# A change to a kernel

A Trainium2 kernel in raw Bass. Each change is traced through the code before it is run; then its result is given, and at the end why.

## The inputs

From the reference program:

~~~python
kernel_name = 'mk_recurrent_d2_jaxref_r4_d43df7'
~~~

The reference program's inputs, by name, type and shape:

~~~text
L0_attn_x: float32 [4, 2048, 256]
L0_attn_Wk: float32 [256, 256]
L0_attn_Wv: float32 [256, 256]
L0_attn_Wr: float32 [256, 256]
L0_attn_Wo: float32 [256, 256]
L0_attn_time_decay: float32 [256]
L0_attn_time_first: float32 [256]
L0_attn_mix_k: float32 [1, 1, 256]
L0_attn_mix_v: float32 [1, 1, 256]
L0_attn_mix_r: float32 [1, 1, 256]
L0_ffn_W1: float32 [256, 1024]
L0_ffn_b1: float32 [1024]
L0_ffn_W2: float32 [1024, 256]
L0_ffn_b2: float32 [256]
L1_attn_W_DQ: float32 [256, 64]
L1_attn_W_UQ: float32 [64, 256]
L1_attn_W_QR: float32 [64, 128]
L1_attn_W_DKV: float32 [256, 64]
L1_attn_W_UK: float32 [64, 256]
L1_attn_W_UV: float32 [64, 256]
L1_attn_W_KR: float32 [256, 8]
L1_attn_W_O: float32 [256, 256]
L1_ffn_W_r: float32 [256, 256]
L1_ffn_W_k: float32 [256, 256]
L1_ffn_W_v: float32 [256, 256]
L1_ffn_mu_r: float32 [256]
L1_ffn_mu_k: float32 [256]
~~~

## The kernel

This version passes the check below. Parts that the changes do not touch are left out, as marked.

~~~python
from contextlib import ExitStack
import numpy as np
import concourse.bass as bass
import concourse.mybir as mybir
F32 = mybir.dt.float32
F16 = mybir.dt.float16
I32 = mybir.dt.int32
ALU = mybir.AluOpType
ACT = mybir.ActivationFunctionType
P = 128
BATCH, SEQ, DIM = 4, 2048, 256
TOKENS = BATCH * SEQ
KT = DIM // P
CH = 512
NCH = TOKENS // CH
CPB = SEQ // CH
TPC = CH // P
# ... lines 18 to 20 left out
HEADS, D_H, D_R, LATENT = 16, 16, 8, 64
D_QK = D_H + D_R
GH = 4
GROUPS = HEADS // GH
VW = 32
# ... lines 26 to 36 left out
def layer0(nc, a, x1_d):
    with ExitStack() as ctx:
        def sb(name, shape, dt=F32):
            return ctx.enter_context(nc.sbuf_tensor(name, shape, dt))
        def sem(name):
            return ctx.enter_context(nc.semaphore(name))
        RING = MT
        X = CPB
        ident = sb("a_ident", [P, P])
# ... lines 46 to 107 left out
        ps_b = ctx.enter_context(nc.psum_tensor("a_ps1", [P, 2, CH], F32))
        ps_c = ctx.enter_context(nc.psum_tensor("a_ps2", [P, 2, CH], F32))
        ps_t = ctx.enter_context(nc.psum_tensor("a_ps3", [P, 2, CH], F32))
# ... lines 111 to 171 left out
        def chunks(eng, body):
            with eng.Fori(0, BATCH - 1) as b:
                for c in range(CPB):
                    body(b, c, CPB)
            for c in range(CPB):
                body(BATCH - 1, c, CPB - 1 - c)
        def count(b, c):
            return b * CPB + c
        with nc.Block() as block:
            @block.sync
            def _(sp):
# ... lines 183 to 185 left out
                for i, name in enumerate(("WrT", "WkT", "WvT")):
                    sp.dma_start(raw_rkv[i], a[name].rearrange("(k p) d -> p k d", p=P)).then_inc(rkv_loaded, 16)
                sp.dma_start(ident[:], a["ident"]).then_inc(small_loaded, 16)
# ... lines 189 to 268 left out
            def _(act):
# ... lines 270 to 288 left out
                def xn_of(n, c):
                    s = c % 2
                    if c % CPB == 0:
# ... lines 292 to 322 left out
                def reciprocal(n):
                    act.wait_ge(den_done, n + 1)
                    nc.scalar.activation(out_den[:], out_den[:], ACT.Ln).then_inc(rden_done, 1)
                    act.wait_ge(rden_done, 2 * n + 1)
                    nc.scalar.activation(out_den[:], out_den[:], ACT.Exp, scale=-1.0).then_inc(rden_done, 1)
                def chunk(n, c, following):
# ... lines 329 to 332 left out
                    for m in range(MT):
                        if m in (0, 1, 3):
                            exponential(n, (0, 1, 3).index(m))
# ... lines 336 to 358 left out
                reciprocal(0)
                mixed_high(1)
                def body(b, c, left):
# ... lines 362 to 364 left out
                    if left >= 1:
                        chunk(n + 1, c + 1, left >= 2)
                        reciprocal(n + 1)
# ... lines 368 to 371 left out
            def _(dve):
                for counts_from_one in (bonus_done, rwkv_done, gate_in_done, prod_done):
                    dve.sem_inc(counts_from_one, 1)
                def layernorm(n, c, turn):
                    dve.wait_ge(x_loaded[c % X], 16 * (turn + 1))
# ... lines 377 to 403 left out
                def old_states(n, c):
                    dve.wait_ge(num_done, n + 1)
                    if c % CPB == 0:
# ... lines 407 to 455 left out
                def scales(group, steps):
                    nc.vector.tensor_scalar(power[:, group].bitcast(I32), bound[:, group].bitcast(I32), 0x7F800000, None,
                                            ALU.bitwise_and).then_inc(bound_done, 1)
                    dve.wait_ge(bound_done, steps + 1)
                    nc.vector.reciprocal(scale[:, group], power[:, group]).then_inc(bound_done, 1)
                    dve.wait_ge(bound_done, steps + 2)
                    nc.vector.tensor_scalar(scale[:, group], scale[:, group], F16_TARGET, None, ALU.mult).then_inc(scale_done, 1)
# ... lines 463 to 524 left out
                def body(b, c, left):
# ... lines 526 to 554 left out
                    dve.wait_ge(x1_stored[c % 2], 16 * (b * (CPB // 2) + c // 2) + 16)
# ... lines 556 to 558 left out
            def _(pe):
                pe.sem_inc(out_done, 1)
                def products(ps, pairs, first=True, last=True):
                    steps = [(l[h], r[g]) for l, r in pairs for h, g in ((0, 0), (0, 1), (1, 0))]
                    for i, (l, r) in enumerate(steps):
                        mm = nc.tensor.matmul(ps, l, r, start=(first and i == 0), stop=(last and i == len(steps) - 1))
                    return mm
                def halves(t, *at):
                    return [t[(slice(None), h) + at] for h in range(2)]
                def transposes(n):
                    pe.wait_ge(xhat_done, TPC * n + TPC)
                    for k in range(KT):
                        for j in range(TPC):
                            last = nc.tensor.transpose(ps_t[:, k, j * P:(j + 1) * P], xhat[:, j, k * P:(k + 1) * P], ident[:])
                    last.then_inc(xt_done, 1)
                def project(ps, w, i):
                    for m in range(KT):
                        last = products(ps[:, m, :], [(halves(w, k, slice(m * P, (m + 1) * P)),
                                                       [mixed_half[:, i, h, k, :] for h in range(2)]) for k in range(KT)])
                    return last
# ... lines 579 to 598 left out
                def ffn(n):
                    pe.wait_ge(dist_done, n + 1)
                    for m in range(MT):
                        pe.wait_ge(hid_low, MT * n + m + 1 + RING)
                        for j in range(TPC):
                            mm = products(ps_ffn[:, j, :], [(halves(hid_half, m, slice(j * P, (j + 1) * P)), halves(w_2, m))],
                                          first=(m == 0 and j % 2 == 0), last=(m == MT - 1 and j % 2 == 1))
                    mm.then_inc(ffn_done, 1)
# ... lines 607 to 621 left out
                def body(b, c, left):
# ... lines 623 to 635 left out
                    for j in range(TPC):
                        for k in range(KT):
                            mm = nc.tensor.matmul(ps_out[:, j, :], rwkv[:, k, j * P:(j + 1) * P], w_o[:, k, :],
                                                  start=(k == 0), stop=(k == KT - 1))
                    mm.then_inc(out_done, 1)
# ... lines 641 to 643 left out
def scratch(nc):
    def dram(name, shape, dt=F32):
        return nc.dram_tensor(name, shape, dt, kind="Internal").ap()
    return {
# ... lines 648 to 652 left out
        "v": dram("v_d", [TOKENS, HEADS * VW]),
        "gate": dram("gate_d", [TOKENS, DIM]),
        "attn": dram("attn_d", [TOKENS, DIM]),
    }
STORES = 8
def layer1_projections(nc, a, d, score_scale, first):
    with ExitStack() as ctx:
        def sb(name, shape, dt=F32):
            return ctx.enter_context(nc.sbuf_tensor(name, shape, dt))
        def sem(name):
            return ctx.enter_context(nc.semaphore(name))
        QW = DIM + 2 * HEADS * D_R
        XS = CPB
        x = sb("b_x", [P, XS, TPC, DIM])
        ident = sb("b_ident", [P, P])
# ... lines 668 to 675 left out
        raw_kr = sb("b_rawkr", [P, KT, VW + D_R])
# ... lines 677 to 683 left out
        w_kr = sb("b_wkr", [P, 2, KT, VW + D_R], F16)
# ... lines 685 to 723 left out
        val = sb("b_val", [P, 2, TPC, HEADS, VW])
# ... lines 725 to 727 left out
        ps_b = ctx.enter_context(nc.psum_tensor("b_ps1", [P, 2, CH], F32))
        ps_c = ctx.enter_context(nc.psum_tensor("b_ps2", [P, 2, CH], F32))
        ps_t = ctx.enter_context(nc.psum_tensor("b_ps3", [P, 2, CH], F32))
# ... lines 731 to 737 left out
        stored = [sem(f"b_stored{i}") for i in range(2)]
# ... lines 739 to 799 left out
        def chunks(eng, body):
            with eng.Fori(0, BATCH - 1) as b:
                for c in range(CPB):
                    body(b, c, CPB)
            for c in range(CPB):
                body(BATCH - 1, c, CPB - 1 - c)
        def count(b, c):
            return b * CPB + c
        def turns(b, c):
            return b * (CPB // 2) + c // 2
        with nc.Block() as block:
            @block.sync
            def _(sp):
                for s in range(2):
                    sp.sem_inc(stored[s], 16)
                sp.dma_start(x[:, 0], x_v3[0]).then_inc(x_loaded[0], 16)
                sp.dma_start(mixes[:], a["mixes1"].rearrange("p (m k) -> p m k", m=2)).then_inc(small_loaded, 16)
                sp.dma_start(ident[:], a["ident"]).then_inc(small_loaded, 16)
# ... lines 818 to 823 left out
                def store(b, c):
                    n, s, t = count(b, c), c % 2, slice(c * CH, (c + 1) * CH)
                    sp.wait_ge(qc_low, n + 1)
                    for h in range(2):
                        sp.dma_start(d["qc"][b, h, :, t].rearrange("(m p) t -> p m t", p=P), qc[:, s, h]).then_inc(stored[s], 16)
                    sp.wait_ge(kr_low, n + 1 + 1)
                    sp.dma_start(d["kr"][b, :, :, t].rearrange("h p t -> p h t"), kr[:, s]).then_inc(stored[s], 16)
                    sp.wait_ge(kc_low, n + 1)
                    for h in range(2):
                        sp.dma_start(d["kc"][b, h, :, t].rearrange("(m p) t -> p m t", p=P), kc[:, s, h]).then_inc(stored[s], 16)
                    sp.wait_ge(qr_low, n + 1)
                    sp.dma_start(d["qr"][b, :, :, t].rearrange("h p t -> p h t"), qr[:, s]).then_inc(stored[s], 16)
                    sp.wait_ge(val_done, n + 1 + 1)
                    sp.dma_start(val_v3[n], val[:, s].rearrange("p j h e -> p j (h e)")).then_inc(stored[s], 16)
                    sp.wait_ge(gate_done, n + 1 + 1)
                    sp.dma_start(gate_v3[n], gate[:, s]).then_inc(stored[s], 16)
                def body(b, c, left):
# ... lines 841 to 845 left out
                    if left == CPB - 1:
                        for s in range(2):
                            sp.wait_ge(stored[s], 16 * STORES * CPB // 2 + 16)
                        load_group(sp, d, first, 0, 0)
                chunks(sp, body)
                for s in range(2):
                    sp.wait_ge(stored[s], 16 * STORES * NCH // 2 + 16)
            @block.gpsimd
            def _(pool):
# ... lines 855 to 881 left out
                for s in range(2):
                    pool.memset(val[:, s, :, :, D_H:D_H + 1], 1.0).then_inc(consts_set, 1)
# ... lines 884 to 887 left out
                def body(b, c, left):
# ... lines 889 to 903 left out
                    pool.wait_ge(stored[s], 16 * STORES * turns(b, c) + 16)
# ... lines 905 to 907 left out
            def _(act):
# ... lines 909 to 925 left out
                def xn_of(n, c):
                    s = c % 2
                    if c % CPB == 0:
# ... lines 929 to 952 left out
                def latents_high(n):
                    for i, f in enumerate((c_factor, ckv_factor)):
# ... lines 955 to 957 left out
                def body(b, c, left):
# ... lines 959 to 961 left out
                    act.wait_ge(stored[s], 16 * STORES * turns(b, c) + 16)
# ... lines 963 to 976 left out
                    nc.scalar.activation(val[:, s, :, :, 0:D_H].rearrange("p j h e -> p (j h) e"),
                                         ps_a[:].rearrange("p a (h e) -> p (a h) e", e=D_H), ACT.Copy, scale=v_factor).then_inc(val_done, 1)
# ... lines 979 to 985 left out
            def _(dve):
                dve.sem_inc(gate_in_done, 1)
                def layernorm(n, c, turn):
                    dve.wait_ge(x_loaded[c % XS], 16 * (turn + 1))
# ... lines 990 to 1021 left out
                for i, (t, column) in enumerate(normed):
# ... lines 1023 to 1046 left out
                nc.vector.reciprocal(scale[:], power[:]).then_inc(bound_done, 1)
# ... lines 1048 to 1062 left out
                for j, (w, halves, i) in enumerate(parts):
# ... lines 1064 to 1069 left out
                def body(b, c, left):
                    n, s, t = count(b, c), c % 2, slice(c * CH, (c + 1) * CH)
                    low = slice(LATENT, 2 * LATENT)
                    for i, column in enumerate((DQ, DKV)):
# ... lines 1074 to 1078 left out
                    for t_k, rows, table in ((k_cos, slice(0, D_R), cos), (k_sin, slice(VW, VW + D_R), sin)):
# ... lines 1080 to 1084 left out
                    for i, (t_q, table) in enumerate(((q_cos, cos), (q_sin, sin))):
# ... lines 1086 to 1109 left out
            def _(pe):
# ... lines 1111 to 1113 left out
                def transposes(n):
                    pe.wait_ge(xhat_done, TPC * n + TPC)
                    for k in range(KT):
                        for j in range(TPC):
                            last = nc.tensor.transpose(ps_t[:, k, j * P:(j + 1) * P], xhat[:, j, k * P:(k + 1) * P], ident[:])
                    last.then_inc(xt_done, 1)
                def products(ps, pairs, terms=((0, 0), (0, 1), (1, 0))):
                    steps = [(l(h), r(g)) for l, r in pairs for h, g in terms]
                    for i, (l, r) in enumerate(steps):
                        mm = nc.tensor.matmul(ps, l, r, start=(i == 0), stop=(i == len(steps) - 1))
                    return mm
                def channels(ps, w, t, columns):
                    return products(ps, [(lambda h, k=k: w[:, h, k, columns], lambda h, k=k: t[:, h, k, :]) for k in range(KT)])
                def tokens(ps, t, w, j):
                    return products(ps, [(lambda h, k=k: t[:, h, k, j * P:(j + 1) * P], lambda h, k=k: w[:, h, k, :]) for k in range(KT)])
                pe.wait_ge(small_loaded, 32)
                transposes(0)
                pe.wait_ge(roots_done, 1)
                pe.wait_ge(w_low, len(parts))
                pe.wait_ge(late_loaded, 48)
                def body(b, c, left):
                    n, s = count(b, c), c % 2
                    pe.wait_ge(val_done, n + 1)
                    pe.wait_ge(xn_low, n + 1)
                    for i, columns in enumerate((LEFT, RIGHT)):
                        channels(ps_a[:, i, :], w_c, xn_half, columns).then_inc(lat_mm, 1)
                    channels(ps_t[0:VW + D_R, 0, :], w_kr, xn_half, slice(None)).then_inc(kr_mm, 1)
                    pe.wait_ge(sig_done, n + 1)
                    pe.wait_ge(xk_low, n + 1)
                    for m in range(KT):
                        mm = channels(ps_b[:, m, :], w_k, xk_half, slice(m * P, (m + 1) * P))
                    mm.then_inc(k_mm, 1)
                    pe.wait_ge(gate_in_done, n + 1)
                    pe.wait_ge(lat_low, 2 * n + 2)
                    both = ((0, 0), (1, 0))
                    for m in range(KT):
                        mm = products(ps_c[:, m, :], [(lambda h: w_q[:, h, m * P:(m + 1) * P], lambda h: lat[:, 0])], both)
                    mm.then_inc(qc_mm, 1)
                    for m in range(2):
                        products(ps_a[:, m, :], [(lambda h: w_q[:, h, DIM + m * P:DIM + (m + 1) * P], lambda h: lat[:, 0])],
                                 both).then_inc(qr_mm, 1)
                    if left >= 1:
                        pe.wait_ge(kr_parts, 2 * n + 2)
                        transposes(n + 1)
                    pe.wait_ge(relu_done, n + 1)
                    pe.wait_ge(xr_low, n + 1)
                    for j in range(TPC):
                        if j == TPC // 2:
                            pe.wait_ge(qc_low, n + 1)
                            for m in range(KT):
                                mm = products(ps_c[:, m, :], [(lambda h: w_uk[:, h, m * P:(m + 1) * P], lambda h: lat[:, 1])], both)
                            mm.then_inc(kc_mm, 1)
                        mm = tokens(ps_r[:, j, :], xr_half, w_r, j)
                    mm.then_inc(r_mm, 1)
                    pe.wait_ge(qr_parts, 3 * n + 2)
                    for j in range(TPC):
                        mm = products(ps_val[:, j, :], [(lambda h: lat[:, 1, j * P:(j + 1) * P], lambda h: w_uv[:, h])], ((0, 0), (0, 1)))
                    mm.then_inc(val_mm, 1)
                    pe.wait_ge(kc_low, n + 1)
                    pe.wait_ge(act_done, n + 1)
                    for j in range(TPC):
                        for k in range(KT):
                            mm = nc.tensor.matmul(ps_kv[:, j, :], act_k[:, k, j * P:(j + 1) * P], w_v[:, k, :],
                                                  start=(k == 0), stop=(k == KT - 1))
                    mm.then_inc(kv_mm, 1)
                chunks(pe, body)
class Operands:
    LOADS = 17
    def __init__(self, ctx, nc, slot):
        self.q = ctx.enter_context(nc.sbuf_tensor(f"c_q{slot}", [KROWS, GH, SEQ], F16))
        self.k = ctx.enter_context(nc.sbuf_tensor(f"c_k{slot}", [KROWS, GH, SEQ], F16))
        self.v = ctx.enter_context(nc.sbuf_tensor(f"c_v{slot}", [P, KEYT, GH * VW], F32))
        self.loaded = ctx.enter_context(nc.semaphore(f"c_loaded{slot}"))
def load_group(sp, d, into, b, g):
    at = 0
    for hq, hk in ((0, 0), (0, 1), (1, 0), (1, 1)):
        for t, name, half in ((into.q, "q", hq), (into.k, "k", hk)):
            src = d[name + "c"][b, half].rearrange("(g h r) t -> g r h t", g=GROUPS, h=GH)[g]
            sp.dma_start(t[at:at + D_H], src).then_inc(into.loaded, 16)
            if name == "q":
                src = d["qr"][b, half].rearrange("(g h r) t -> g r h t", g=GROUPS, h=GH)[g]
            else:
                src = d["kr"][b, half].rearrange("r (o t) -> r o t", o=1).to_broadcast([D_R, GH, SEQ])
            sp.dma_start(t[at + D_H:at + D_QK], src).then_inc(into.loaded, 16)
        at += D_QK
    src = d["v"].rearrange("(b m p) (g e) -> b g p m e", b=BATCH, p=P, g=GROUPS)[b, g]
    sp.dma_start(into.v[:], src).then_inc(into.loaded, 16)
# ... lines 1201 to 1211 stand in the diff
    PAIRS = BATCH * GROUPS // 2
    HALF = GH // 2
    NBUF, NPROB = 3, 4
    bufs = [h % NBUF for h in range(2 * N)]
    if bufs[-1] == 0:
        bufs[-2], bufs[-1] = bufs[-1], bufs[-2]
    before = []
    for h in range(2 * N):
        back = [g for g in range(h - 2 * N, h) if bufs[g] == bufs[h]]
        before.append(back[-1])
    diags = [i for i, (s, c, kt) in enumerate(steps) if kt >= TPC * c]
    def offset(i):
        _, c, kt = steps[i]
        return max(0, kt - TPC * c) * P
    with ExitStack() as ctx:
        def sb(name, shape, dt=F32):
            return ctx.enter_context(nc.sbuf_tensor(name, shape, dt))
        def sem(name):
            return ctx.enter_context(nc.semaphore(name))
        slots = (first, Operands(ctx, nc, 1))
        probs = sb("c_probs", [P, NPROB, GH, CH])
        causal = sb("c_causal", [P, HALF, P])
        o_t = sb("c_ot", [P, 2, CH])
        recip = sb("c_recip", [P, 2, TPC, GH])
        attn = sb("c_attn", [P, 2, TPC, GH, D_H])
        ps_s = ctx.enter_context(nc.psum_tensor("c_ps_s", [P, NBUF, HALF, CH], F32))
        ps_o = ctx.enter_context(nc.psum_tensor("c_ps_o", [P, 2, CH], F32))
        ps_tok = ps_o[:].rearrange("p a (j h e) -> p a j h e", j=TPC, h=GH)
        causal_set = sem("c_causal_set")
        stored = [sem(f"c_stored{i}") for i in range(2)]
        qk_done = sem("c_qk_done")
        exp_done = sem("c_exp_done")
        clip_done = sem("c_clip_done")
        mask_done = sem("c_mask_done")
        pv_done = sem("c_pv_done")
        ot_done = sem("c_ot_done")
        tok_done = sem("c_tok_done")
        recip_done = sem("c_recip_done")
        norm_done = sem("c_norm_done")
        def pairs(eng, body):
            with eng.Fori(0, PAIRS - 1) as i:
                body(i, False)
            body(PAIRS - 1, True)
        attn_v = d["attn"].rearrange("(b c j p) (g e) -> b c g p j e", c=CPB, j=TPC, p=P, g=GROUPS)
        with nc.Block() as block:
            @block.sync
            def _(sp):
                for s in range(2):
                    sp.sem_inc(stored[s], 16)
                sp.dma_start(ahead.ident[:], a["ident"]).then_inc(ahead.ident_loaded, 16)
                load_group(sp, d, slots[1], 0, 1)
                for n in range(NCH):
                    sp.dma_start(ahead.gate[:, n], token_view(d["gate"])[n]).then_inc(ahead.rest_loaded, 16)
                sp.dma_start(ahead.w_o[:], a["W_O"].rearrange("(k p) n -> p k n", p=P)).then_inc(ahead.rest_loaded, 16)
# ... lines 1266 to 1275 stand in the diff
                    if last:
                        for s in range(2):
                            sp.wait_ge(stored[s], 16 * (GROUPS * CPB // 2) + 16)
                        for n in range(ahead.SLOTS):
                            sp.dma_start(ahead.attn[:, n], token_view(d["attn"])[n]).then_inc(ahead.attn_loaded[n], 16)
                pairs(sp, body)
                for s in range(2):
                    sp.wait_ge(stored[s], 16 * BATCH * GROUPS * CPB // 2 + 16)
            @block.scalar
            def _(act):
                act.sem_inc(exp_done, NBUF)
                unscale = act.alloc_register("c_unscale")
                act.load(unscale, score_scale[0:1, 0:1].bitcast(I32))
                def body(i, last):
                    for st in range(N):
                        o = offset(st)
                        for h in range(2):
                            hs = 2 * st + h
                            if h == 0:
                                act.wait_ge(pv_done, N * i + st + 1)
                            act.wait_ge(qk_done, 2 * N * i + hs + 1)
                            nc.scalar.activation(probs[:, st % NPROB, h * HALF:(h + 1) * HALF, o:CH], ps_s[:, bufs[hs], :, o:CH],
                                                 ACT.Exp, scale=unscale).then_inc(exp_done, 1)
                pairs(act, body)
            @block.vector
            def _(dve):
# ... lines 1302 to 1315 stand in the diff
                    o = offset(st)
                    for h in range(2):
                        hs = 2 * st + h
                        dve.wait_ge(exp_done, 2 * N * i + hs + 1 + NBUF)
                        tile = probs[:, st % NPROB, h * HALF:(h + 1) * HALF, o:CH]
                        nc.vector.tensor_scalar(tile, tile, P_MAX, P_MIN, ALU.min, ALU.max).then_inc(clip_done, 1)
                for st in range(AHEAD):
                    clip(0, st)
                for st in range(LEAD):
                    clip(0, st + AHEAD)
                def body(i, last):
                    todo = {}
                    for e, st in enumerate(ends):
                        todo.setdefault(st, []).append((rows_out, e))
                        todo.setdefault(st + 3, []).append((normalise, e))
                    for st in range(LEAD, N + LEAD):
                        if st + AHEAD < N:
                            clip(i, st + AHEAD)
                        elif not last:
                            clip(i + 1, st + AHEAD - N)
                        for task, e in todo.get(st, []):
                            task(i, e)
                pairs(dve, body)
            @block.gpsimd
            def _(pool):
                pool.memset(causal[:], 1.0).then_inc(causal_set, 1)
                pool.wait_ge(causal_set, 1)
                pool.affine_select(out=causal[:], in_=causal[:], compare_op=ALU.is_ge, fill=0.0, base=0,
                                   pattern=[[0, HALF], [1, P]], channel_multiplier=-1).then_inc(causal_set, 1)
                pool.wait_ge(causal_set, 2)
                def body(i, last):
                    for st in diags:
                        o = offset(st)
                        for h in range(2):
                            pool.wait_ge(clip_done, 2 * N * i + 2 * st + h + 1)
                            tile = probs[:, st % NPROB, h * HALF:(h + 1) * HALF, o:o + P]
                            nc.gpsimd.tensor_tensor(tile, tile, causal[:], ALU.mult).then_inc(mask_done, 1)
                pairs(pool, body)
            @block.tensor
            def _(pe):
                pe.sem_inc(pv_done, NPROB)
                pe.wait_ge(ahead.ident_loaded, 16)
# ... lines 1358 to 1364 stand in the diff
                        pe.wait_ge(exp_done, 2 * N * i + before[hs] + 1 + NBUF)
                        for j in range(HALF):
                            mm = nc.tensor.matmul(ps_s[:, bufs[hs], j, o:CH], slots[s].k[:, h * HALF + j, kt * P:(kt + 1) * P],
                                                  slots[s].q[:, h * HALF + j, c * CH + o:(c + 1) * CH], start=True, stop=True)
                        mm.then_inc(qk_done, 1)
# ... lines 1370 to 1391 stand in the diff
                for st in range(LEAD):
                    scores(0, st + AHEAD)
                    values(0, st)
                def body(i, last):
                    todo = {}
                    for e, st in enumerate(ends):
                        todo.setdefault(st + 2, []).append(e)
                    for st in range(LEAD, N + LEAD):
                        if st + AHEAD < N:
                            scores(i, st + AHEAD)
                        elif not last:
                            scores(i + 1, st + AHEAD - N)
                        if st < N:
                            values(i, st)
                        elif not last:
                            values(i + 1, st - N)
                        for e in todo.get(st, []):
                            tokens(i, e)
                pairs(pe, body)
class Ahead:
    SLOTS = 4
    def __init__(self, ctx, nc):
        def sb(name, shape):
            return ctx.enter_context(nc.sbuf_tensor(name, shape, F32))
        def sem(name):
            return ctx.enter_context(nc.semaphore(name))
        self.ident = sb("d_ident", [P, P])
        self.w_o = sb("d_wo", [P, KT, DIM])
        self.gate = sb("d_gate", [P, NCH, TPC, DIM])
        self.attn = sb("d_attn", [P, self.SLOTS, TPC, DIM])
        self.ident_loaded = sem("d_ident_loaded")
        self.rest_loaded = sem("d_rest_loaded")
        self.attn_loaded = [sem(f"d_attn_loaded{i}") for i in range(self.SLOTS)]
def layer1_output(nc, d, ahead, out):
    with ExitStack() as ctx:
        def sb(name, shape, dt=F32):
            return ctx.enter_context(nc.sbuf_tensor(name, shape, dt))
        def sem(name):
            return ctx.enter_context(nc.semaphore(name))
        SLOTS = ahead.SLOTS
        ident, w_o, gate, attn, attn_loaded = ahead.ident, ahead.w_o, ahead.gate, ahead.attn, ahead.attn_loaded
        x1 = sb("d_x1", [P, SLOTS, TPC, DIM])
        attn_t = sb("d_attn_t", [P, 2, KT, CH])
        prod = sb("d_prod", [P, SLOTS, TPC, DIM])
        ps_t = ctx.enter_context(nc.psum_tensor("d_ps_t", [P, 2, KT, CH], F32))
        ps_o = ctx.enter_context(nc.psum_tensor("d_ps_o", [P, 2, TPC, DIM], F32))
        x1_loaded = [sem(f"d_x1_loaded{i}") for i in range(SLOTS)]
        stored = [sem(f"d_stored{i}") for i in range(SLOTS)]
        t_mm = sem("d_t_mm")
        t_done = sem("d_t_done")
        out_mm = sem("d_out_mm")
        prod_done = sem("d_prod_done")
        sum_done = sem("d_sum_done")
        attn_v, x1_v, out_v = token_view(d["attn"]), token_view(d["x1"]), token_view(out)
        ROUNDS = NCH // SLOTS
        def rounds(eng, body):
            with eng.Fori(0, ROUNDS - 1) as i:
                body(i, False)
            body(ROUNDS - 1, True)
        with nc.Block() as block:
            @block.sync
            def _(sp):
                for s in range(SLOTS):
                    sp.sem_inc(stored[s], 16)
                def load_x1(n, s):
                    sp.dma_start(x1[:, s], x1_v[n]).then_inc(x1_loaded[s], 16)
                for s in range(SLOTS):
                    load_x1(s, s)
                def body(i, last):
                    for s in range(SLOTS):
                        n = SLOTS * i + s
                        sp.wait_ge(sum_done, n + 1)
                        sp.dma_start(out_v[n], prod[:, s]).then_inc(stored[s], 16)
                        if not last:
                            sp.dma_start(attn[:, s], attn_v[n + SLOTS]).then_inc(attn_loaded[s], 16)
                            load_x1(n + SLOTS, s)
                rounds(sp, body)
                for s in range(SLOTS):
                    sp.wait_ge(stored[s], 16 * ROUNDS + 16)
            @block.tensor
            def _(pe):
                pe.sem_inc(out_mm, 2)
                pe.wait_ge(ahead.rest_loaded, 16 * NCH + 16)
                def transposes(i, s):
                    pe.wait_ge(attn_loaded[s], 16 * i + 16)
                    for k in range(KT):
                        for j in range(TPC):
                            mm = nc.tensor.transpose(ps_t[:, s % 2, k, j * P:(j + 1) * P], attn[:, s, j, k * P:(k + 1) * P], ident[:])
                    mm.then_inc(t_mm, 1)
                def product(i, s):
# ... lines 1482 to 1484 left out
                    for j in range(TPC):
                        for k in range(KT):
                            mm = nc.tensor.matmul(ps_o[:, s % 2, j, :], attn_t[:, s % 2, k, j * P:(j + 1) * P], w_o[:, k, :],
                                                  start=(k == 0), stop=(k == KT - 1))
                    mm.then_inc(out_mm, 1)
                transposes(0, 0)
                def body(i, last):
                    for s in range(SLOTS):
                        if s + 1 < SLOTS:
                            transposes(i, s + 1)
                        elif not last:
# ... lines 1496 to 1499 left out
            def _(act):
                def body(i, last):
# ... lines 1502 to 1508 left out
            def _(dve):
                dve.sem_inc(prod_done, 2)
                dve.wait_ge(ahead.rest_loaded, 16 * NCH + 16)
                def body(i, last):
                    for s in range(SLOTS):
# ... lines 1514 to 1516 left out
                        dve.wait_ge(stored[s], 16 * i + 16)
                        nc.vector.tensor_tensor(prod[:, s], ps_o[:, s % 2], gate[:, n], ALU.mult).then_inc(prod_done, 1)
# ... lines 1519 to 1521 left out
def build(nc, a, out):
    d = scratch(nc)
    layer0(nc, a, d["x1"])
    with ExitStack() as ctx:
# ... lines 1526 to 1528 left out
        ahead = Ahead(ctx, nc)
        attention(nc, a, d, score_scale, first, ahead)
        layer1_output(nc, d, ahead, out)
# ... lines 1532 to 1538 left out
def layout(inputs):
# ... lines 1540 to 1544 left out
    arrays = {
        "x": np.reshape(i["L0_attn_x"], (TOKENS, DIM)),
        "ident": np.eye(P, dtype=np.float32),
# ... lines 1548 to 1552 left out
        "Wkr": np.concatenate([w_kr] * (VW // D_R) + [swap(w_kr)], axis=1),
# ... lines 1554 to 1572 left out
~~~

## The check

Each version is built for the chip and then run in the instruction-level simulator with its race detector on. The run must end, and the outputs must be finite and agree with the reference within bounds. A version can fail by a data race, a semaphore race, a deadlock, NaN or inf, wrong values, a read of memory that it has not written, or a refusal by the build. The simulator fills memory that was never written with NaN and refuses most reads of bytes that still belong to an earlier tile.

## Change 1, to the kernel above

~~~diff
--- before.py
+++ after.py
@@ -1201,11 +1201,20 @@
 def token_view(t):
     return t.rearrange("(n j p) c -> n p j c", j=TPC, p=P)
 def attention(nc, a, d, score_scale, first, ahead):
-    tiles = [[kt for j in range(TPC) for kt in [TPC * c + j] + [c * j + f for f in range(c)]] for c in range(CPB)]
-    steps = [(s, c, kt) for s in range(2) for c in range(CPB) for kt in tiles[c]]
+    tiles = [[(c, kt) for j in range(TPC) for kt in [TPC * c + j] + [c * j + f for f in range(c)]] for c in range(CPB)]
+    every = CPB - 1
+    last = [step for j in range(TPC) for step in tiles[-1][every * j:every * (j + 1)] + [tiles[0][j]]] + tiles[-1][every * TPC:]
+    group = [step for c in range(1, CPB - 1) for step in tiles[c]] + last
+    steps = [(s, c, kt) for s in range(2) for c, kt in group]
     N = len(steps)
-    starts = [i for i, (s, c, kt) in enumerate(steps) if kt == tiles[c][0]]
-    ends = [i for i, (s, c, kt) in enumerate(steps) if kt == tiles[c][-1]]
+    starts = [i for i, (s, c, kt) in enumerate(steps) if (c, kt) == tiles[c][0]]
+    ends = [i for i, (s, c, kt) in enumerate(steps) if (c, kt) == tiles[c][-1]]
+    chunk_of = [steps[i][:2] for i in ends]
+    turn = {steps[i][:2]: n % 2 for n, i in enumerate(starts)}
+    turn.update({(1, c): 1 - turn[0, c] for c in range(CPB)})
+    held = [turn[key] for key in chunk_of]
+    holder = [max(f for f in range(e - len(ends), e) if held[f] == held[e] and ends[f] - (N if f < 0 else 0) < starts_at)
+              for e, starts_at in ((e, next(i for i in starts if steps[i][:2] == chunk_of[e])) for e in range(len(ends)))]
     AHEAD = 3
     LEAD = 3
     NC = len(ends)
@@ -1266,10 +1275,9 @@
                 def body(i, last):
                     for s in range(2):
                         b, g = (i * 2 + s) // GROUPS, (i * 2 + s) % GROUPS
-                        for c in range(CPB):
-                            e = s * CPB + c
+                        for e in range(s * CPB, (s + 1) * CPB):
                             sp.wait_ge(norm_done, NC * i + e + 1 + 2)
-                            sp.dma_start(attn_v[b, c, g], attn[:, c % 2].rearrange("p j h e -> p j (h e)")).then_inc(stored[c % 2], 16)
+                            sp.dma_start(attn_v[b, chunk_of[e][1], g], attn[:, e % 2].rearrange("p j h e -> p j (h e)")).then_inc(stored[e % 2], 16)
                         if not last:
                             sp.wait_ge(pv_done, N * i + (s + 1) * N // 2 + NPROB)
                             load_group(sp, d, slots[s], ((i + 1) * 2 + s) // GROUPS, ((i + 1) * 2 + s) % GROUPS)
@@ -1302,14 +1310,14 @@
                 dve.sem_inc(norm_done, 2)
                 def rows_out(i, e):
                     dve.wait_ge(pv_done, N * i + ends[e] + 1 + NPROB)
-                    nc.vector.tensor_copy(o_t[:, e % 2, :], ps_o[:, e % 2, :]).then_inc(ot_done, 1)
+                    nc.vector.tensor_copy(o_t[:, e % 2, :], ps_o[:, held[e], :]).then_inc(ot_done, 1)
                 def normalise(i, e):
                     a = e % 2
                     dve.wait_ge(tok_done, NC * i + e + 1)
-                    nc.vector.reciprocal(recip[:, a], ps_tok[:, a, :, :, D_H]).then_inc(recip_done, 1)
+                    nc.vector.reciprocal(recip[:, a], ps_tok[:, held[e], :, :, D_H]).then_inc(recip_done, 1)
                     dve.wait_ge(stored[a], 16 * (NC // 2 * i + e // 2) + 16)
                     dve.wait_ge(recip_done, NC * i + e + 1)
-                    nc.vector.tensor_tensor(attn[:, a], ps_tok[:, a, :, :, 0:D_H],
+                    nc.vector.tensor_tensor(attn[:, a], ps_tok[:, held[e], :, :, 0:D_H],
                                             recip[:, a].rearrange("p j (h o) -> p j h o", o=1).to_broadcast([P, TPC, GH, D_H]),
                                             ALU.mult).then_inc(norm_done, 1)
                 def clip(i, st):
@@ -1358,7 +1366,7 @@
                 def scores(i, st):
                     s, c, kt = steps[st]
                     o = offset(st)
-                    if st in starts and c == 0:
+                    if (c, kt) == group[0]:
                         pe.wait_ge(slots[s].loaded, 16 * Operands.LOADS * (i + 1))
                     for h in range(2):
                         hs = 2 * st + h
@@ -1370,22 +1378,22 @@
                 def values(i, st):
                     s, c, kt = steps[st]
                     o = offset(st)
-                    e = s * CPB + c
+                    e = chunk_of.index((s, c))
                     if st in starts:
-                        pe.wait_ge(norm_done, NC * i + e - 2 + 1 + 2)
+                        pe.wait_ge(norm_done, NC * i + holder[e] + 1 + 2)
                     if st in diags:
                         pe.wait_ge(mask_done, 2 * len(diags) * i + 2 * diags.index(st) + 2)
                     else:
                         pe.wait_ge(clip_done, 2 * N * i + 2 * st + 2)
                     for j in range(GH):
-                        mm = nc.tensor.matmul(ps_o[j * VW:(j + 1) * VW, c % 2, o:CH], slots[s].v[:, kt, j * VW:(j + 1) * VW],
+                        mm = nc.tensor.matmul(ps_o[j * VW:(j + 1) * VW, held[e], o:CH], slots[s].v[:, kt, j * VW:(j + 1) * VW],
                                               probs[:, st % NPROB, j, o:CH], start=(st in starts), stop=(st in ends),
                                               tile_position=(0, j * VW))
                     mm.then_inc(pv_done, 1)
                 def tokens(i, e):
                     pe.wait_ge(ot_done, NC * i + e + 1)
                     for j in range(TPC):
-                        mm = nc.tensor.transpose(ps_o[:, e % 2, j * P:(j + 1) * P], o_t[:, e % 2, j * P:(j + 1) * P], ahead.ident[:])
+                        mm = nc.tensor.transpose(ps_o[:, held[e], j * P:(j + 1) * P], o_t[:, e % 2, j * P:(j + 1) * P], ahead.ident[:])
                     mm.then_inc(tok_done, 1)
                 for st in range(AHEAD):
                     scores(0, st)
~~~

### Trace

1. The diff, hunk by hunk.
 - Hunk 1: `tiles` holds (c, kt) pairs. `group` reorders a group's 40 steps and interleaves chunk 0 into chunk 3. `starts`, `ends`, `chunk_of`, `turn`, `held` and `holder` are compile-time tables.
 - Hunk 2 (SP): stores run over e, with `attn[:, e % 2]`, `stored[e % 2]` and DRAM index `chunk_of[e][1]`.
 - Hunk 3 (DVE): `ps_o` and `ps_tok` are indexed by `held[e]`; `o_t`, `recip` and `attn` stay on e % 2.
 - Hunk 4 (PE `scores`): the `loaded` wait keys on `group[0]`.
 - Hunk 5 (PE `values`, `tokens`): bank `held[e]`, and a `norm_done` wait on `holder[e]`.

2. Step table. With CPB = TPC = 4, `tiles[1]` takes steps 0-7 and `tiles[2]` takes 8-19. `last` is (3,12),(3,0),(3,1),(0,0),(3,2),(3,13),(3,3),(0,1),(3,4),(3,5),(3,14),(0,2),(3,6),(3,7),(3,8),(0,3),(3,15),(3,9),(3,10),(3,11), which is steps 20-39. All 4+8+12+16 = 40 tiles appear once, and N = 80. `starts` = 0, 8, 20, 23, 40, 48, 60, 63. `ends` = 7, 19, 35, 39, 47, 59, 75, 79. `chunk_of` orders the chunks 1, 2, 0, 3 per group, and NC = 8.

3. Banks. `turn` over the starts gives chunks 1, 2, 3, 0 of group 0 the values 0, 1, 0, 1; the update flips them for group 1. So `held` = [0,1,1,0,1,0,0,1]. Do two open chunks ever share a bank? Bank 0 serves steps 0-7, 20-39, 48-59, 63-75, then step 0 of the next pair (80). Bank 1 serves 8-19, 23-35, 40-47, 60-79, then 88. No intervals overlap within a bank. `ps_o` is [P, 2, CH] in F32, so each slot is exactly one 2 KiB bank. The Trainium skill's PSUM page says a `first_mm` clears a bank × quadrant's bits, so the start of chunk 0 at step 23 in bank 1 cannot touch chunk 3's sum in bank 0.

4. `holder`, by hand. e=0 starts at 0: f=-1 has bank 1; f=-2 has bank 0 and end 75-80 = -5, giving -2. e=1 gives -1 (79-80 < 8). e=2 starts at 23 in bank 1: f=1, end 19. e=3 starts at 20 in bank 0: f=2 and f=1 are bank 1, f=0 fits. e=4 gives 2 (35 < 40). e=5 gives 3 (39 < 48). e=6 gives 5 (59 < 63). e=7 gives 4 (47 < 60). Each is the bank's real previous occupant, and the `max` is never empty.

5. Values of the start wait, `NC * i + holder[e] + 1 + 2`. At i=0, e=0 needs 1 and e=1 needs 2; `dve.sem_inc(norm_done, 2)` meets both. At i=1, e=0 needs 9; pair 0's e=6 normalise brings `norm_done` to 2+7 = 9. For the last pair, e=7 needs 8·7+4+3 = 63, which is 2+56+5, the count after its e=4. Each wait therefore covers the last DVE read of the bank, and through `tok_done` the last transpose too.

6. Does the tight start deadlock? `values(23)` waits for normalise(1). PE issues `tokens(1)` at loop st = 21, after `values(21)`. DVE reaches normalise(1) at st = 22, after clip(25). Clip 25 needs exp(25), which needs `pv_done` ≥ 26, meaning values through 21, and scores(25), issued by PE at st = 22. All precede `values(23)`. Group 1 repeats it: start 63, tokens 61, normalise 62. Start 40 needs normalise(2) at DVE st = 38, whose clip(41) needs values(37) and scores(41), also earlier. Across pairs, start 80 needs e=6's normalise at st = 78; step 88 needs e=7's at st = 82. No cycle.

7. DVE and PE task order. Rows-out run at 7, 19, 35, 39, 47, 59, 75, 79; normalises at 10, 22, 38, 42, 50, 62, 78, 82; tokens at 9, 21, 37, 41, 49, 61, 77, 81. All three are in e order, and the last fits below N + LEAD = 83. `ot_done`, `tok_done` and `recip_done` thus keep the meaning "e+1 finished".

8. Is `o_t[:, e % 2]` overwritten while a transpose reads it? Rows-out of e=3 writes slot 1 at 39; slot 1's reader was tokens(1), and normalise(1) at 22 already waited for its `tok_done`. For e=4, tokens(2) is covered by normalise(2) at 38. The other parities follow the same order. Reads and writes of `o_t` both use e % 2, while bank reads and writes use `held[e]` in copy, transpose, reciprocal and multiply alike.

9. Bank collision. DVE copies bank 1 after step 35 while PE writes bank 0 (36-39). Rows-out of e=3 reads bank 0 while PE starts e=4 in bank 1. Transposes wait `ot_done`, and normalise waits `tok_done`. In each case the bank read by DVE is not the bank PE is writing.

10. Stores. `stored[a]` must reach 16·(4i + e//2)+16; each pair adds four stores per parity, as SP issues them in e order. For e=2 the wait is 32: the initial 16 plus store 0. Thus one DMA per semaphore is in flight. The DRAM row uses chunk 1, 2, 0, 3, matching the data. The end totals stay at 32 stores per parity, and batch 0 still has eight per parity for the early attention loads.

11. Loads. `(c, kt) == group[0]` = (1,4) holds at steps 0 and 40 only, the first score of each slot. SP reloads slot s after values of all 40 steps: `pv_done` 40+4 or 80+4. Reloading slot 0 needs e=3's normalise at st = 42, long before scores(i+1, 0) at st = 77.

12. Masks, offsets and probabilities. Diagonals number 16 per group and Pool walks `diags` in step order, so `diags.index(st)` matches. Every start has kt = 4c, so o = 0 and the first matmul overwrites all 512 columns. N % NPROB = 0 and the `bufs`/`before` tables depend on N only. Per-chunk summation order is unchanged, so values should be too. `last` is shadowed by the parameter of `body`, and no inner function reads the list.

13. Forecast. No fault was found. The riskiest new access is the start matmul of chunk 0 at step 23 into bank 1, only four steps after chunk 2 left it; `pe.wait_ge(norm_done, NC * i + holder[e] + 1 + 2)` with holder 1 closes it. A pass is expected.

Verdict before the run: it passes the check (chance of passing: 94 in 100).

### Result

The version passed the check.

## Why change 1 passed

A near version deadlocked:

~~~text
DeadlockException: Deadlock detected!
simulate(): machine quiescent with 7 timeline(s) still parked — deadlock:
  Core 0: PE waits for DVE, DVE waits for ACT, ACT waits for PE.
  The program has branches, so an instruction said to be still to come may never run.
  Core 0: PE is stuck at I-10374 (RegisterAlu, just before kernel.py:1388): c_norm_done (Sem241) is 4 and must be >= 5. DVE I-8250 (TensorTensor, kernel.py:1319) adds 1 on each pass of its loop, and DVE is stuck in that loop at I-8513; 15 more instructions would add to it.
[cut]
~~~

From that version to this one:

~~~diff
--- before.py
+++ after.py
@@ -1203,5 +1203,6 @@
 def attention(nc, a, d, score_scale, first, ahead):
     tiles = [[(c, kt) for j in range(TPC) for kt in [TPC * c + j] + [c * j + f for f in range(c)]] for c in range(CPB)]
-    last = [step for j in range(TPC) for step in tiles[-1][CPB * j:CPB * j + CPB - 1] + [tiles[0][j]] + tiles[-1][CPB * j + CPB - 1:CPB * j + CPB]]
+    every = CPB - 1
+    last = [step for j in range(TPC) for step in tiles[-1][every * j:every * (j + 1)] + [tiles[0][j]]] + tiles[-1][every * TPC:]
     group = [step for c in range(1, CPB - 1) for step in tiles[c]] + last
     steps = [(s, c, kt) for s in range(2) for c, kt in group]
~~~

The place most easily broken is reuse of a `ps_o` bank. `values` at a chunk's first step waits `pe.wait_ge(norm_done, NC * i + holder[e] + 1 + 2)`. PE issues the transposes of a chunk ending at step E only after `values(E+2)`. DVE reaches its normalise at st = E+3, behind clip(E+6). That clip needs exp(E+6), and ACT's `pv_done` wait needs values through E+2. By the code, then, the bank's next start must be at least E+3.

With `every = CPB - 1`, chunk 0 ends at 35 and 75. The tightest gaps are 19 to 23 and 59 to 63, four steps each; 35 to 40 and 75 to 80 are five.

The near version put chunk 0's last tile at 38, with `ends` 7, 19, 38, 39. Start 40 has holder 2, so it needs 0+2+1+2 = 5. Normalises of e=0 and e=1 had brought `norm_done` to 4, which the message reports. The third sits behind clip(44), which needs exp(44), which needs `pv_done` ≥ 45, meaning values through 40: the very step that waits. This matches the printed cycle PE, DVE, ACT. The message does not name step 44; the code gives it. The line keeping this away is the new `last`.

On a chip. No chip run of this version is shown, and a pass in the simulator leaves that open.

The trace in hindsight. The forecast was right. Step 6 decided it: it traced tokens, clip, exp and `pv_done` in full for start 23 and, more briefly, set starts 40, 63, 80 and 88 against the normalises they need; the same count applied to the end at 38 and the start at 40 gives the near version's deadlock. Steps 2 to 4 supply the tables it rests on, and they recount correctly, including holder 2 for start 40. The pass settles, for the simulator, the doubts on bank sharing, `o_t` reuse and store order in steps 3, 8 and 10. Step 13 named start 23 as riskiest, at a gap of four. Start 40, at five, is the one the near version broke by cutting it to two. None of these steps rests on a left-out line.

To carry over. When the step order of a software-pipelined loop is changed, compute for each buffer the gap from the old holder's last step to the new holder's first. Compare it with the steps that the release itself needs through every engine, here at least three.
